# Two transformer layers with attention, top-2 expert routing and expert feed-forward

A Trainium2 kernel in raw Bass, and a series of changes to it. Each change is traced through the code, then its result is given.

The kernel runs two layers, each with attention, normalisation with routing, and expert feed-forward tiles. In `causal_attention` the 32 sequences pass through a four-stage software pipeline: in step t the stages A, B, C and D work on sequences t, t - 1, t - 2 and t - 3, which project, score, weigh and write out. The tensor engine fills PSUM banks that the stages share: `bank_m[0]` and `bank_m[1]` take projections, stacked rows, values and turned maxima in succession, and `bank_m[2]` takes weighted sums, transposes and the output projection. The scalar and vector engines evacuate these banks to SBUF, and the Pool engine builds masked keys, applies the causal mask and scatters rows. Inside `causal_attention` counting semaphores order the engines; each wait names the count that an earlier reader or writer of the buffer must have reached.

## The inputs

The reference program's inputs, by name, type and shape:

~~~text
L0_attn_encodings: float32 [32, 256, 128]
L0_attn_attn_W: float32 [128, 384]
L0_attn_attn_b: float32 [384]
L0_attn_out_W: float32 [128, 128]
L0_attn_out_b: float32 [128]
L0_ffn_Wg: float32 [8, 128]
L0_ffn_W1: float32 [8, 512, 128]
L0_ffn_b1: float32 [8, 512]
L0_ffn_W2: float32 [8, 128, 512]
L0_ffn_b2: float32 [8, 128]
L1_attn_W_qkv: float32 [384, 128]
L1_ffn_shared_up: float32 [512, 128]
L1_ffn_shared_gate: float32 [512, 128]
L1_ffn_shared_down: float32 [128, 512]
L1_ffn_routed_up: float32 [7, 512, 128]
L1_ffn_routed_gate: float32 [7, 512, 128]
L1_ffn_routed_down: float32 [7, 128, 512]
L1_ffn_router_w: float32 [7, 128]
~~~

## The kernel

This version passes the check below. Parts that the changes do not touch are left out, as marked.

~~~python
from contextlib import ExitStack
import numpy as np
import concourse.bass as bass
from concourse import mybir
from concourse.alu_op_type import AluOpType as ALU
F32 = mybir.dt.float32
F32R = mybir.dt.float32r
BF16 = mybir.dt.bfloat16
I32 = mybir.dt.int32
ACT = mybir.ActivationFunctionType
AX = mybir.AxisListType
P = 128
D = 128
BATCH, SEQ = 32, 256
TOKENS = BATCH * SEQ
TILES = TOKENS // P
GROUP = 4
GROUPS = TILES // GROUP
H, HS = 16, D // 16
HG, HM = 4, 4
MAX_ROW = 96
HID = 512
CH = HID // P
E0, E1 = 8, 7
TOP = 2
FT = 256
NT0, NT1 = ((TOP * TOKENS + e * (FT - 1)) // FT for e in (E0, E1))
ROWS = FT * (NT0 + 1)
ZEROED = 16 * P
NEG = -1.0e30
EPS = 1e-5
C_ID, C_TRI, C_ONE, C_MB, C_RM, C_REV, C_TB = 0, 128, 256, 384, 512, 520, 528
C_ALL = C_TB + NT0
# ... lines 34 to 53 left out
class Routing:
    def __init__(self, ctx, nc, name, experts, tiles):
        sb = lambda n, s, d: ctx.enter_context(nc.sbuf_tensor(f"{name}_{n}", s, d))
# ... lines 57 to 63 left out
def norm_and_route(nc, layer, x, xn, xnT, const, const_bf, gateT, routing, gated_softmax, background,
                   x_in=None, const_loaded=None, const_bf_set=None, results=None):
    E = routing.experts
    ident = const[:, C_ID:C_ID + P]
    with ExitStack() as ctx:
        sb = lambda n, s, d=F32: ctx.enter_context(nc.sbuf_tensor(f"{layer}_{n}", s, d))
        pb = lambda n, s, d=F32: ctx.enter_context(nc.psum_tensor(f"{layer}_{n}", s, d))
        sem = lambda n: ctx.enter_context(nc.semaphore(f"{layer}_{n}"))
# ... lines 72 to 99 left out
        def wait(eng, semaphore, value):
            if not isinstance(value, int) or value > 0:
                eng.wait_ge(semaphore, value)
        def steps(eng, step):
            for g in range(4):
                step(g, g % 2, g // 2, range(g + 1))
            with eng.Fori(0, (GROUPS - 4) // 2) as r:
                for i in range(2):
                    step(2 * r + (4 + i), i, r + 2, range(4))
            for g in range(GROUPS, GROUPS + 3):
                step(g, g % 2, g // 2, range(g - GROUPS + 1, 4))
        @block.vector
        def _(dve):
# ... lines 113 to 129 left out
            def moments(g, i):
# ... lines 131 to 135 left out
                nc.vector.tensor_tensor(mean[i][:], m_even, m_odd, ALU.add)
                nc.vector.tensor_tensor(dmean[i][:], m_even, m_odd, ALU.subtract).then_inc(moments_ready, 1)
                nc.vector.tensor_tensor(var[i][:], q_even, q_odd, ALU.add).then_inc(moments_ready, 1)
                dve.wait_ge(moments_ready, 5 * g + 3)
# ... lines 140 to 143 left out
            def inverse_root(g, i):
# ... lines 145 to 151 left out
                for n, op in enumerate(ops):
                    op().then_inc(stats_ready, 1)
                    if n + 1 < len(ops):
                        dve.wait_ge(stats_ready, 6 * g + n + 1)
            def step(g, i, turn, stages):
                if 0 in stages:
                    take_group(g, i, turn)
# ... lines 159 to 181 left out
            if gated_softmax:
                chained(nc.vector.tensor_tensor(base[:], logits[:], wide(top1), ALU.subtract))
                nc.vector.tensor_tensor(t1[:], top2[:], top1[:], ALU.subtract).then_inc(exp_asked, 1)
                dve.wait_ge(exp_ready, 1)
                chained(nc.vector.reduce_sum(t2[:], score[:], AX.X))
# ... lines 187 to 193 left out
            else:
                nc.vector.tensor_tensor(t1[:], top2[:], top1[:], ALU.subtract).then_inc(exp_asked, 1)
                dve.wait_ge(exp_ready, 1)
                chained(nc.vector.tensor_scalar(t2[:], t1[:], 1.0, None, ALU.add))
# ... lines 198 to 227 left out
        def _(sp):
            def step(g, i, turn, stages):
                if 1 in stages:
                    sp.wait_ge(xn_ready, g)
                    sp.dma_start(xn[:, bass.ds(GROUP * (g - 1), GROUP), :], xn_now[1 - i][:]).then_inc(xn_kept[1 - i], 16)
                if 2 in stages:
                    sp.wait_ge(xnT_ready, g - 1)
                    sp.dma_start(xnT[:, bass.ds(GROUP * P * (g - 2), GROUP * P)], xnT_now[i][:]).then_inc(xnT_kept[i], 16)
            steps(sp, step)
            for i in range(2):
                sp.wait_ge(xn_kept[i], 16 * (GROUPS // 2))
                sp.wait_ge(xnT_kept[i], 16 * (GROUPS // 2))
# ... lines 240 to 262 left out
        def _(act):
            def normalise(g, i, turn):
                act.wait_ge(stats_ready, 6 * g + 6)
                wait(act, turned_ready, g - 1)
                wait(act, xn_kept[i], 16 * turn)
                for t in range(GROUP):
                    last = nc.scalar.activation(xn_now[i][:, t:t + 1, :], x[:, bass.ds(GROUP * g + t, 1), :], ACT.Identity,
                                                bias=shift[i][:, t:t + 1], scale=rstd[i][:, t:t + 1])
                last.then_inc(xn_ready, 1)
            def take_turned(g, i, turn):
                act.wait_ge(turned_ready, g + 1)
                wait(act, logit_ready, g - 1)
                wait(act, xnT_kept[i], 16 * turn)
                nc.scalar.activation(xnT_now[i][:], turned[i][:], ACT.Copy).then_inc(xnT_ready, 1)
            def step(g, i, turn, stages):
                if 0 in stages:
                    act.wait_ge(var_ready, g + 1)
                    wait(act, stats_ready, 6 * (g - 1))
                    nc.scalar.activation(root[i][:], var[i][:], ACT.Sqrt).then_inc(root_ready, 1)
                if 1 in stages:
                    normalise(g - 1, 1 - i, turn - 1 + i)
                if 2 in stages:
                    take_turned(g - 2, i, turn - 1)
            steps(act, step)
            act.wait_ge(exp_asked, 1)
            if gated_softmax:
                nc.scalar.activation(score[:], base[:], ACT.Exp)
            nc.scalar.activation(t1[:], t1[:], ACT.Exp).then_inc(exp_ready, 1)
        @block.tensor
        def _(pe):
# ... lines 293 to 298 left out
            def score_experts(g, i):
# ... lines 300 to 304 left out
                last.then_inc(logit_ready, 1)
            def step(g, i, turn, stages):
                if 1 in stages:
                    turn_group(g - 1, 1 - i)
                if 2 in stages:
                    score_experts(g - 2, i)
            if const_loaded is not None:
# ... lines 312 to 319 left out
START = 16
UNROLL = 6
NY = 3
class Tile:
    def __init__(self, turn, place):
        self.turn, self.place = turn + place // UNROLL, place % UNROLL
    @property
    def i(self):
        return UNROLL * self.turn + self.place
    def back(self, n):
        return Tile(self.turn, self.place - n)
# ... lines 331 to 345 left out
def pack_cols(gated):
    return 3 * HID if gated else 2 * HID + CH + D
def expert_tiles(nc, layer, tiles, const, packs, gated, routed, rows_in, rows_out, routing, x=None, xnT=None, out=None):
    ident = const[:, C_ID:C_ID + P]
    W = pack_cols(gated)
    S = FT // P
    with ExitStack() as ctx:
        sb = lambda n, s, d=F32: ctx.enter_context(nc.sbuf_tensor(f"{layer}_{n}", s, d))
        pb = lambda n, s, d=F32: ctx.enter_context(nc.psum_tensor(f"{layer}_{n}", s, d))
        sem = lambda n: ctx.enter_context(nc.semaphore(f"{layer}_{n}"))
# ... lines 356 to 464 left out
        def _(act):
            def step(tile):
                i, j = tile.i, tile.place
                if gated:
                    for half in range(2):
                        act.wait_ge(hid_ready, START + 4 * i + 2 * half + 1)
                        act.wait_ge(hT_ready, START + 2 * i - 1 + half)
                        nc.scalar.activation(silu[half][:], hid_ps[2 * half][:], ACT.Silu).then_inc(silu_ready, 1)
                else:
                    act.wait_ge(y_ready, START + i - 1)
                    for half in range(2):
                        act.wait_ge(hid_ready, START + 2 * i + half + 1)
                        for c in range(2):
                            b = 2 * HID + 2 * half + c
                            last = nc.scalar.activation(hT[j % 2][:, 2 * half + c, :], hid_ps[2 * (j % 2) + half][:, c, :],
                                                        ACT.Gelu, bias=wp(j)[:, b:b + 1])
                        last.then_inc(hT_ready, 1)
            if not gated:
                act.sem_inc(hT_ready, START)
            over_tiles(act, 0, tiles, step)
# ... lines 485 to 541 left out
        def _(pool):
            for i in range(tiles if not routed else 0):
                if i >= UNROLL:
                    pool.wait_ge(added, i - UNROLL + 1)
                for s in range(S):
                    for k in range(TOP):
                        at = bass.IndirectOffsetOnAxis(ap=routing.slot[k][:, S * i + s:S * i + s + 1], axis=0)
                        nc.gpsimd.indirect_dma_start(got[i % UNROLL][s][k][:], None, rows_out, at).then_inc(gathered[i % UNROLL], 16)
def scatter_of(nc, xn, rows, routing, scattered):
    def scatter(pool, first, end):
        for t in range(first, end):
            for k in range(TOP):
                at = bass.IndirectOffsetOnAxis(ap=routing.slot[k][:, t:t + 1], axis=0)
                nc.gpsimd.indirect_dma_start(rows, at, xn[:, t, :], None).then_inc(scattered, 16)
    def wait_for_all(pool):
        pool.wait_ge(scattered, 16 * TOP * TILES)
    return scatter, wait_for_all
def causal_attention(nc, x, xnT, const, const_bf, w_q, w_k, w_v, b_qk, b_v, w_out, b_out, selectors, scatter,
                     scattered_all):
# ... lines 561 to 563 left out
    with ExitStack() as ctx:
        sb = lambda n, s, d=F32: ctx.enter_context(nc.sbuf_tensor(f"att_{n}", s, d))
        pb = lambda n, s, d=F32: ctx.enter_context(nc.psum_tensor(f"att_{n}", s, d))
        sem = lambda n: ctx.enter_context(nc.semaphore(f"att_{n}"))
        select = sb("select", [P, 2, 2, HG, P], F32R)
        xT = [sb(f"xT{i}", [P, SEQ]) for i in range(2)]
        full = sb("full", [P, 2, SEQ])
        high, low = (sb(n, [P, 2, SEQ], F32R) for n in ("high", "low"))
        q_rows = [sb(f"q_rows{i}", [P, HG, SEQ], F32R) for i in range(2)]
        k_rows = sb("k_rows", [P, HG, SEQ])
        k_member = [sb(f"k_member{i}", [P, HG, HM, SEQ], F32R) for i in range(2)]
        v_ones = [sb(f"v_ones{i}", [P, 2, H, 32]) for i in range(2)]
        maxima = sb("maxima", [P, 2, H])
        minus_max = sb("minus_max", [P, 2, HG, 2, HM], BF16)
        probs_a = [sb(f"probs_a{i}", [P, HM, SEQ]) for i in range(2)]
        probs_b = [sb(f"probs_b{i}", [P, HM, P]) for i in range(2)]
        oT = sb("oT", [P, HG, SEQ])
        inv = sb("inv", [P, H])
# ... lines 582 to 588 left out
        xT_in = [sem(f"xT_in{i}") for i in range(2)]
        qk_filled, qk_biased, high_set, halves, stack_q, stack_k, q_ready, k_kept, k_ready, v_filled, v_ready = (
            sem(n) for n in ("qk_filled", "qk_biased", "high_set", "halves", "stack_q", "stack_k", "q_ready", "k_kept",
                             "k_ready", "v_filled", "v_ready"))
        s_ready, max_ready, minus_high, minus_ready, max_turned, rows_ready = (
            sem(n) for n in ("s_ready", "max_ready", "minus_high", "minus_ready", "max_turned", "rows_ready"))
        a_ready, b_ready, exp_a, exp_b, probs_ready, weighed, oT_ready = (
            sem(n) for n in ("a_ready", "b_ready", "exp_a", "exp_b", "probs_ready", "weighed", "oT_ready"))
        back_filled, inv_ready, otok_ready, cols_filled, cols_ready, out_filled, out_taken, x_added = (
            sem(n) for n in ("back_filled", "inv_ready", "otok_ready", "cols_filled", "cols_ready", "out_filled", "out_taken",
# ... lines 599 to 601 left out
        def wait(eng, semaphore, value):
            if not isinstance(value, int) or value > 0:
                eng.wait_ge(semaphore, value)
        def steps(eng, step):
            step(0, 0, "A")
            step(1, 1, "AB")
            step(2, 0, "ABC")
            with eng.Fori(0, (BATCH - 4) // 2) as r:
                step(2 * r + 3, 1, "ABCD")
                step(2 * r + 4, 0, "ABCD")
            step(BATCH - 1, 1, "ABCD")
            step(BATCH, 0, "BCD")
            step(BATCH + 1, 1, "CD")
            step(BATCH + 2, 0, "D")
        @block.tensor
        def _(pe):
            def project_qk(s, p):
                pe.wait_ge(xT_in[p], 8 * (s - p) + 16)
                wait(pe, rows_ready, 2 * s - 3)
                wait(pe, q_ready, 2 * s)
                for which, w in enumerate((w_q, w_k)):
                    last = nc.tensor.matmul(bank_m[0][:, which * SEQ:(which + 1) * SEQ], w[:], xT[p][:],
                                            start=(which == 0), stop=(which == 1), skip_group_check=True)
                last.then_inc(qk_filled, 1)
            def stack(s, which, half):
                if half == 0:
                    pe.wait_ge(halves, 2 * s + 1 + which)
                    if which == 1:
                        wait(pe, v_ready, s)
                else:
                    pe.wait_ge((q_ready, k_kept)[which], 2 * s + 1)
                for g in range(2):
                    for n, part in enumerate((high, low)):
                        last = nc.tensor.matmul(bank_m[which][:, g * SEQ:(g + 1) * SEQ], select[:, which, n, 2 * half + g, :],
                                                part[:, which, :], start=(g + n == 0), stop=(g + n == 2), skip_group_check=True)
                last.then_inc((stack_q, stack_k)[which], 1)
            def project_v(s, p):
                wait(pe, rows_ready, 2 * s)
                pe.wait_ge(k_kept, 2 * s + 2)
                for t in range(2):
                    last = nc.tensor.matmul(bank_m[1][:, t * D:(t + 1) * D], xT[p][:, t * P:(t + 1) * P], w_v[:],
                                            start=(t == 0), stop=(t == 1), skip_group_check=True)
                last.then_inc(v_filled, 1)
            def scores(s, p, first, end):
                for u in range(first, end):
                    g, t, pair = u // 4, u // 2 % 2, u % 2
                    if u % 8 == 0:
                        pe.wait_ge(q_ready, 2 * s + u // 8 + 1)
                        pe.wait_ge(k_ready, 2 * HM * s + HM * (u // 8 + 1))
                    bank = bank_s[u % 2]
                    wait(pe, max_ready, 16 * s + (u - 1))
                    for k in range(2):
                        nc.tensor.matmul(bank[:, k, :], q_rows[p][:, g, t * P:(t + 1) * P], k_member[p][:, g, 2 * pair + k, :],
                                         start=(k == 0), stop=False, skip_group_check=True)
                    nc.tensor.matmul(bank[:, :, t * P:(t + 1) * P], ident_bf, causal,
                                     start=False, stop=True, skip_group_check=True).then_inc(s_ready, 1)
            def turn_maxima(s, half, stages):
                pe.wait_ge(minus_ready, s + 1)
                if "A" in stages:
                    pe.wait_ge((q_ready, k_kept)[half], 2 * s + 4)
                elif half == 0:
                    pe.wait_ge(rows_ready, 2 * s - 1)
                else:
                    pe.wait_ge(v_ready, s + 1)
                for g in range(2):
                    for t in range(2):
                        last = nc.tensor.matmul(bank_m[half][MAX_ROW:MAX_ROW + 2 * HM, g * SEQ + t * P:g * SEQ + (t + 1) * P],
                                                minus_max[:, t, 2 * half + g, :, :].rearrange("p a m -> p (a m)"), ident_bf,
                                                start=(g + t == 0), stop=(g + t == 2), skip_group_check=True)
                last.then_inc(max_turned, 1)
            def shifted(s, p, g, pair):
                n = 2 * g + pair
                if n == 0:
                    pe.wait_ge(rows_ready, 2 * s + 1)
                if n == 4:
                    pe.wait_ge(rows_ready, 2 * s + 2)
                wait(pe, exp_a, 8 * s + n - 1)
                for k in range(2):
                    last = nc.tensor.matmul(bank_a[pair][:, k, :], k_member[p][:, g, 2 * pair + k, 0:P], q_rows[p][:, g, :],
                                            start=(k == 0), stop=(k == 1), skip_group_check=True)
                last.then_inc(a_ready, 1)
                wait(pe, exp_b, 8 * s + n)
                for k in range(2):
                    last = nc.tensor.matmul(bank_b[:, k, :], k_member[p][:, g, 2 * pair + k, P:2 * P], q_rows[p][:, g, :],
                                            start=(k == 0), stop=(k == 1), skip_group_check=True)
                last.then_inc(b_ready, 1)
            def weigh(s, p, g):
                pe.wait_ge(probs_ready, 8 * s + 2 * g + 2)
                if g == 0:
                    wait(pe, out_taken, s)
                if g == 2:
                    pe.wait_ge(oT_ready, 2 * s + 1)
                at = (g % 2) * SEQ
                for m in range(HM):
                    nc.tensor.matmul(bank_m[2][32 * m:32 * m + 32, at:at + SEQ], v_ones[p][:, 0, HM * g + m, :], probs_a[g % 2][:, m, :],
                                     start=True, stop=False, skip_group_check=True)
                for m in range(HM):
                    last = nc.tensor.matmul(bank_m[2][32 * m:32 * m + 32, at + P:at + SEQ], v_ones[p][:, 1, HM * g + m, :],
                                            probs_b[g % 2][:, m, :], start=False, stop=True, skip_group_check=True)
                last.then_inc(weighed, 1)
            def turn_back(s, t):
                pe.wait_ge(oT_ready, 2 * s + 2)
                if t == 1:
                    pe.wait_ge(otok_ready, 2 * s + 1)
                for g in range(HG):
                    last = nc.tensor.transpose(bank_m[2][:, g * P:(g + 1) * P], oT[:, g, t * P:(t + 1) * P], ident)
                last.then_inc(back_filled, 1)
            def to_columns(s):
                pe.wait_ge(otok_ready, 2 * s + 2)
                for t in range(2):
                    last = nc.tensor.transpose(bank_m[2][:, t * P:(t + 1) * P], o_tok[t][:].rearrange("p h d -> p (h d)"), ident)
                last.then_inc(cols_filled, 1)
            def project_out(s):
                pe.wait_ge(cols_ready, s + 1)
                for t in range(2):
                    last = nc.tensor.matmul(bank_m[2][:, t * D:(t + 1) * D], o_cols[:, t * P:(t + 1) * P], w_out[:],
                                            start=(t == 0), stop=(t == 1), skip_group_check=True)
                last.then_inc(out_filled, 1)
            def step(t, p, stages):
                a, b, c, d = (t - i for i in range(4))
                A, B, C, D_ = (n in stages for n in "ABCD")
                q = 1 - p
                if B: scores(b, q, 0, 2)
                if D_: turn_back(d, 0)
                if A: project_qk(a, p)
                if B: scores(b, q, 2, 3)
                if C: shifted(c, p, 0, 0)
                if B: scores(b, q, 3, 4)
                if D_: turn_back(d, 1)
                if C: shifted(c, p, 0, 1)
                if B: scores(b, q, 4, 5)
                if B: project_v(b, q)
                if D_: to_columns(d)
                if B: scores(b, q, 5, 6)
                if C: shifted(c, p, 1, 0)
                if B: scores(b, q, 6, 7)
                if D_: project_out(d)
                if C: shifted(c, p, 1, 1)
                if B: scores(b, q, 7, 8)
                if A: stack(a, 0, 0)
                if C: weigh(c, p, 0)
                if B: scores(b, q, 8, 9)
                if A: stack(a, 1, 0)
                if C: shifted(c, p, 2, 0)
                if B: scores(b, q, 9, 10)
                if C: weigh(c, p, 1)
                if B: scores(b, q, 10, 11)
                if C: shifted(c, p, 2, 1)
                if B: scores(b, q, 11, 12)
                if C: shifted(c, p, 3, 0)
                if B: scores(b, q, 12, 13)
                if A: stack(a, 0, 1)
                if B: scores(b, q, 13, 14)
                if C: shifted(c, p, 3, 1)
                if B: scores(b, q, 14, 15)
                if A: stack(a, 1, 1)
                if B: scores(b, q, 15, 16)
                if C: weigh(c, p, 2)
                if C: weigh(c, p, 3)
                for half in range(2):
                    if B: turn_maxima(b, half, stages)
            pe.wait_ge(constants_set, 1)
            steps(pe, step)
        @block.sync
        def _(sp):
            def load(s, p):
                wait(sp, v_filled, s - 1)
                sp.dma_start(xT[p][:], xnT[:, bass.ds(s * SEQ, SEQ)]).then_inc(xT_in[p], 16)
            for s in range(2):
                load(s, s)
            with sp.Fori(0, BATCH // 2 - 1) as r:
                for p in range(2):
                    load(2 * r + (2 + p), p)
            for p in range(2):
                sp.wait_ge(xT_in[p], 8 * BATCH)
        @block.scalar
        def _(act):
            def add_bias(s):
                act.wait_ge(qk_filled, s + 1)
                wait(act, halves, 2 * s)
                for which in range(2):
                    nc.scalar.activation(full[:, which, :], bank_m[0][:, which * SEQ:(which + 1) * SEQ], ACT.Identity,
                                         bias=b_qk[:, which:which + 1]).then_inc(qk_biased, 1)
            def keep_k(s, half):
                act.wait_ge(stack_k, 2 * s + half + 1)
                wait(act, k_ready, 2 * HM * s - HM + HM * half)
                nc.scalar.activation(k_rows[:, 2 * half:2 * half + 2, :], bank_m[1][:].rearrange("p (g q) -> p g q", g=2),
                                     ACT.Identity, bias=const[:, C_RM + HM:C_RM + HM + 1]).then_inc(k_kept, 1)
            def exponentials(s, g, pair):
                n = 2 * g + pair
                act.wait_ge(a_ready, 8 * s + n + 1)
                wait(act, weighed, 4 * s + (g - 1))
                two = slice(2 * pair, 2 * pair + 2)
                nc.scalar.activation(probs_a[g % 2][:, two, :], bank_a[pair][:], ACT.Exp, scale=HS ** -0.5).then_inc(exp_a, 1)
                act.wait_ge(b_ready, 8 * s + n + 1)
                nc.scalar.activation(probs_b[g % 2][:, two, :], bank_b[:, :, P:2 * P], ACT.Exp, scale=HS ** -0.5).then_inc(exp_b, 1)
            def keep_maxima(s, p, half):
                act.wait_ge(max_turned, 2 * s + half + 1)
                at = slice(MAX_ROW, MAX_ROW + 2 * HM)
                nc.scalar.activation(q_rows[p][at, 2 * half:2 * half + 2, :], bank_m[half][at, :].rearrange("p (g q) -> p g q", g=2),
                                     ACT.Copy).then_inc(rows_ready, 1)
            def keep_oT(s, half):
                act.wait_ge(weighed, 4 * s + 2 * half + 2)
                nc.scalar.activation(oT[:, 2 * half:2 * half + 2, :], bank_m[2][:].rearrange("p (g q) -> p g q", g=2),
                                     ACT.Copy).then_inc(oT_ready, 1)
            def keep_cols(s):
                act.wait_ge(cols_filled, s + 1)
                nc.scalar.activation(o_cols[:], bank_m[2][:, 0:SEQ], ACT.Copy).then_inc(cols_ready, 1)
            def step(t, p, stages):
                a, b, c, d = (t - i for i in range(4))
                A, B, C, D_ = (n in stages for n in "ABCD")
                q = 1 - p
                if A: add_bias(a)
                if C: exponentials(c, 0, 0)
                if C: exponentials(c, 0, 1)
                if D_: keep_cols(d)
                if C: exponentials(c, 1, 0)
                if C: exponentials(c, 1, 1)
                if A: keep_k(a, 0)
                if C: exponentials(c, 2, 0)
                if C: keep_oT(c, 0)
                if C: exponentials(c, 2, 1)
                if C: exponentials(c, 3, 0)
                if C: exponentials(c, 3, 1)
                if A: keep_k(a, 1)
                if C: keep_oT(c, 1)
                for half in range(2):
                    if B: keep_maxima(b, q, half)
            steps(act, step)
        @block.vector
        def _(dve):
            def split(s):
                for which in range(2):
                    dve.wait_ge(qk_biased, 2 * s + which + 1)
                    wait(dve, (stack_q, stack_k)[which], 2 * s)
                    nc.vector.tensor_copy(high[:, which, :], full[:, which, :]).then_inc(high_set, 1)
                for which in range(2):
                    dve.wait_ge(high_set, 2 * s + which + 1)
                    nc.vector.tensor_tensor(low[:, which, :], full[:, which, :], high[:, which, :].bitcast(F32),
                                            ALU.subtract).then_inc(halves, 1)
            def keep_q(s, p, half):
                dve.wait_ge(stack_q, 2 * s + half + 1)
                wait(dve, b_ready, 8 * s - 12 + 4 * half)
                nc.vector.tensor_copy(q_rows[p][:, 2 * half:2 * half + 2, :],
                                      bank_m[0][:].rearrange("p (g q) -> p g q", g=2)).then_inc(q_ready, 1)
            def keep_v(s, p):
                dve.wait_ge(v_filled, s + 1)
                wait(dve, weighed, 4 * s - 4)
                nc.vector.tensor_tensor(v_ones[p][:, :, :, 0:HS], bank_m[1][:, 0:2 * D].rearrange("p (t h d) -> p t h d", t=2, h=H),
                                        b_v[:].rearrange("p (h d) -> p h d", h=H).unsqueeze(1).to_broadcast([P, 2, H, HS]),
                                        ALU.add).then_inc(v_ready, 1)
            def reduce(s, first, end):
                for u in range(first, end):
                    t, h = u // 2 % 2, HM * (u // 4) + 2 * (u % 2)
                    dve.wait_ge(s_ready, 16 * s + u + 1)
                    nc.vector.reduce_max(maxima[:, t, h:h + 2], bank_s[u % 2][:, :, 0:(t + 1) * P], AX.X).then_inc(max_ready, 1)
            def split_maxima(s):
                dve.wait_ge(max_ready, 16 * (s + 1))
                wait(dve, max_turned, 2 * s)
                high, low = (minus_max[:, :, :, a, :].rearrange("p t g m -> p (t g) m") for a in range(2))
                src = maxima[:].rearrange("p t (g m) -> p (t g) m", m=HM)
                nc.vector.tensor_scalar(high, src, -1.0, None, ALU.mult).then_inc(minus_high, 1)
                dve.wait_ge(minus_high, s + 1)
                nc.vector.scalar_tensor_tensor(low, src, -1.0, high, ALU.mult, ALU.subtract).then_inc(minus_ready, 1)
            def normalise(s, t):
                dve.wait_ge(back_filled, 2 * s + t + 1)
                heads = bank_m[2][:].rearrange("p (h c) -> p h c", c=32)
                nc.vector.reciprocal(inv[:], heads[:, :, HS]).then_inc(inv_ready, 1)
                dve.wait_ge(inv_ready, 2 * s + t + 1)
                nc.vector.tensor_tensor(o_tok[t][:], heads[:, :, 0:HS], inv[:].unsqueeze(2).to_broadcast([P, H, HS]),
                                        ALU.mult).then_inc(otok_ready, 1)
            def add_out(s):
                dve.wait_ge(out_filled, s + 1)
                nc.vector.tensor_tensor(with_bias[:], bank_m[2][:, 0:2 * D].rearrange("p (t d) -> p t d", t=2),
                                        b_out[:].unsqueeze(1).to_broadcast([P, 2, D]), ALU.add).then_inc(out_taken, 1)
                dve.wait_ge(out_taken, s + 1)
                at = x[:, bass.ds(2 * s, 2), :]
                nc.vector.tensor_tensor(at, at, with_bias[:], ALU.add).then_inc(x_added, 1)
            def step(t, p, stages):
                a, b, c, d = (t - i for i in range(4))
                A, B, C, D_ = (n in stages for n in "ABCD")
                q = 1 - p
                if B: reduce(b, 0, 2)
                if D_: normalise(d, 0)
                if A: split(a)
                if B: reduce(b, 2, 4)
                if D_: normalise(d, 1)
                if B: reduce(b, 4, 5)
                if B: keep_v(b, q)
                if B: reduce(b, 5, 7)
                if D_: add_out(d)
                if B: reduce(b, 7, 8)
                if A: keep_q(a, p, 0)
                if B: reduce(b, 8, 13)
                if A: keep_q(a, p, 1)
                if B: reduce(b, 13, 16)
                if B: split_maxima(b)
            for p in range(2):
                nc.vector.memset(v_ones[p][:], 0.0)
            nc.vector.tensor_copy(select[:].rearrange("p a b g r -> p (a b g r)"), selectors[:]).then_inc(zero_set, 1)
            dve.wait_ge(zero_set, 1)
            for p in range(2):
                last = nc.vector.memset(v_ones[p][:, :, :, HS:HS + 1], 1.0)
            last.then_inc(constants_set, 1)
            dve.wait_ge(constants_set, 1)
            steps(dve, step)
        @block.gpsimd
        def _(pool):
            def member_keys(s, half):
                of = slice(2 * half, 2 * half + 2)
                pool.wait_ge(k_kept, 2 * s + half + 1)
                wait(pool, b_ready, 8 * s - 12 + 4 * half)
                for m in range(HM):
                    nc.gpsimd.tensor_scalar(k_member[s % 2][:, of, m, :], k_rows[:, of, :],
                                            const[:, C_RM + m:C_RM + m + 1], 1.0, ALU.mult, ALU.mult).then_inc(k_ready, 1)
            def keep_causal(s, g):
                for ready, block_of in ((exp_a, probs_a[g % 2][:, :, 0:P]), (exp_b, probs_b[g % 2][:])):
                    pool.wait_ge(ready, 8 * s + 2 * g + 2)
                    nc.gpsimd.affine_select(out=block_of, in_=block_of, pattern=[[0, HM], [1, P]], compare_op=ALU.is_ge,
                                            fill=0.0, base=0, channel_multiplier=-1).then_inc(probs_ready, 1)
            for t in range(BATCH + 2):
                for half in range(2):
                    if t > 1:
                        keep_causal(t - 2, 2 * half)
                        keep_causal(t - 2, 2 * half + 1)
                    if t < BATCH:
                        member_keys(t, half)
                if t < BATCH:
                    scatter(pool, 2 * t, 2 * t + 2)
            scattered_all(pool)
def attention(nc, x, xnT, const, w_q, w_k, w_v, scatter, scattered_all):
    ident = const[:, C_ID:C_ID + P]
    with ExitStack() as ctx:
        sb = lambda n, s, d=F32: ctx.enter_context(nc.sbuf_tensor(f"att1_{n}", s, d))
        pb = lambda n, s, d=F32: ctx.enter_context(nc.psum_tensor(f"att1_{n}", s, d))
        sem = lambda n: ctx.enter_context(nc.semaphore(f"att1_{n}"))
        xT = [sb(f"xT{i}", [P, SEQ]) for i in range(2)]
        qT, kT = sb("qT", [P, SEQ]), sb("kT", [P, SEQ])
        v = [sb(f"v{i}", [P, 2, D]) for i in range(2)]
        top = sb("top", [P, 2])
        minus_top = [sb(f"minus_top{i}", [P, 2]) for i in range(2)]
# ... lines 943 to 954 left out
        def wait(eng, semaphore, value):
            if not isinstance(value, int) or value > 0:
                eng.wait_ge(semaphore, value)
        def steps(eng, new, old, both):
            new(0, 0)
            both(1, 1)
            with eng.Fori(0, BATCH // 2 - 1) as r:
                both(2 * r + 2, 0)
                both(2 * r + 3, 1)
            old(BATCH - 1, 1)
        @block.tensor
        def _(pe):
            def project(s, p):
                pe.wait_ge(xT_in[p], 8 * (s - p) + 16)
                wait(pe, qk_taken, 2 * s)
                for which, w in enumerate((w_q, w_k)):
                    last = nc.tensor.matmul(qk_ps[:, which, :], w[:], xT[p][:], start=(which == 0), stop=(which == 1),
                                            skip_group_check=True)
                last.then_inc(qk_ready, 1)
            def project_v(s, p):
                wait(pe, v_taken, s)
                for t in range(2):
                    last = nc.tensor.matmul(v_ps[:, t, :], xT[p][:, t * P:(t + 1) * P], w_v[:], start=(t == 0), stop=(t == 1),
                                            skip_group_check=True)
                last.then_inc(v_ready, 1)
            def scores(s, p):
                pe.wait_ge(qk_taken, 2 * s + 2)
                wait(pe, probs_ready, 2 * s - 2)
                for t in range(2):
                    last = nc.tensor.matmul(s_ps[p][:, t, :], qT[:, t * P:(t + 1) * P], kT[:], start=(t == 0), stop=(t == 1),
                                            skip_group_check=True)
                last.then_inc(s_ready, 1)
            def turn(s, p):
# ... lines 988 to 992 left out
                last.then_inc(turned_ready, 1)
            def weigh(s, p):
                pe.wait_ge(probsT_ready, s + 1)
                pe.wait_ge(v_taken, s + 1)
                wait(pe, x_added, s)
                for t in range(2):
                    for k in range(2):
                        last = nc.tensor.matmul(o_ps[:, t, :], probsT[:, k, t, :], v[p][:, k, :], start=(k == 0), stop=(k == 1))
                last.then_inc(o_ready, 1)
            def new(s, p):
                project(s, p)
                project_v(s, p)
                scores(s, p)
            def old(s, p):
                turn(s, p)
                weigh(s, p)
            def both(s, p):
                project(s, p)
                turn(s - 1, 1 - p)
                project_v(s, p)
                scores(s, p)
                weigh(s - 1, 1 - p)
            steps(pe, new, old, both)
        @block.sync
        def _(sp):
            def load(s, p):
                wait(sp, v_ready, s - 1)
                sp.dma_start(xT[p][:], xnT[:, bass.ds(s * SEQ, SEQ)]).then_inc(xT_in[p], 16)
            for s in range(2):
                load(s, s)
            with sp.Fori(0, BATCH // 2 - 1) as r:
                for p in range(2):
                    load(2 * r + (2 + p), p)
            for p in range(2):
                sp.wait_ge(xT_in[p], 8 * BATCH)
        @block.scalar
        def _(act):
            def take_qk(s):
                act.wait_ge(qk_ready, s + 1)
                wait(act, s_ready, s)
                nc.scalar.activation(qT[:], qk_ps[:, 0, :], ACT.Copy, scale=D ** -0.5).then_inc(qk_taken, 1)
                nc.scalar.activation(kT[:], qk_ps[:, 1, :], ACT.Copy).then_inc(qk_taken, 1)
            def exponentials(s, p):
                act.wait_ge(minus_ready, s + 1)
                wait(act, turned_ready, s - 1)
                wait(act, x_added, s - 1)
                for t in range(2):
                    nc.scalar.activation(probs[p][:, t, :], s_ps[p][:, t, :], ACT.Exp, bias=minus_top[p][:, t:t + 1],
                                         accum_out=total[p][:, t:t + 1]).then_inc(probs_ready, 1)
            def take_turned(s):
                act.wait_ge(turned_ready, s + 1)
                wait(act, o_ready, s)
                nc.scalar.activation(probsT[:], turned[:], ACT.Copy).then_inc(probsT_ready, 1)
            def new(s, p):
                take_qk(s)
                exponentials(s, p)
            def old(s, p):
                take_turned(s)
            def both(s, p):
                take_qk(s)
                take_turned(s - 1)
                exponentials(s, p)
            steps(act, new, old, both)
        @block.vector
# ... lines 1057 to 1067 left out
            def add_out(s, p):
                dve.wait_ge(probs_ready, 2 * s + 2)
                wait(dve, x_added, s)
                nc.vector.reciprocal(inv[:], total[p][:]).then_inc(inv_ready, 1)
                dve.wait_ge(inv_ready, s + 1)
                dve.wait_ge(o_ready, s + 1)
                for t in range(2):
                    at = x[:, bass.ds(2 * s + t, 1), :].squeeze(1)
                    last = nc.vector.scalar_tensor_tensor(at, o_ps[:, t, :], inv[:, t:t + 1], at, ALU.mult, ALU.add)
                last.then_inc(x_added, 1)
# ... lines 1078 to 1088 left out
        def _(pool):
            scatter(pool, 0, TILES)
            scattered_all(pool)
def program(nc, x_in, constants, gate0, gate1, att0, att1, packs0, packs1, out):
    rows_in, rows_out = (nc.dram_tensor(n, [rows, D], F32, kind="Internal").ap() for n, rows in (("rows_in", ROWS), ("rows_out", FT * NT0)))
    with ExitStack() as ctx:
        def sb(name, shape, dt=F32):
            return ctx.enter_context(nc.sbuf_tensor(name, shape, dt))
# ... lines 1097 to 1101 left out
        const_in, const_bf_set, zero_set, rows_zeroed = (
            ctx.enter_context(nc.semaphore(n)) for n in ("const_in", "const_bf_set", "zero_set", "rows_zeroed"))
        att_in, scattered = ([ctx.enter_context(nc.semaphore(f"{n}{l}")) for l in range(2)] for n in ("att_in", "scattered"))
# ... lines 1105 to 1108 left out
            def _(sp):
                for dst, src in ((const[:], constants), (gates[0][:], gate0), (gates[1][:], gate1)):
                    sp.dma_start(dst, src).then_inc(const_in, 16)
# ... lines 1112 to 1115 left out
        with ExitStack() as layer:
            parts = [layer.enter_context(nc.sbuf_tensor(f"att0_w{i}", list(a.shape), F32)) for i, a in enumerate(att0)]
            with nc.sbuf_tensor("zero", [P, ZEROED], F32) as zero:
# ... lines 1119 to 1132 left out
        with ExitStack() as layer:
            parts = [layer.enter_context(nc.sbuf_tensor(f"att1_w{i}", list(a.shape), F32)) for i, a in enumerate(att1)]
# ... lines 1135 to 1140 left out
def kernel(L0_attn_encodings, L0_attn_attn_W, L0_attn_attn_b, L0_attn_out_W, L0_attn_out_b, L0_ffn_Wg, L0_ffn_W1, L0_ffn_b1,
# ... lines 1142 to 1155 left out
    E = E0
# ... lines 1157 to 1168 left out
    ap = {n: nc.dram_tensor(f"in_{n}", a.shape, mybir.dt.from_np(a.dtype), kind="ExternalInput").ap() for n, a in arrays.items()}
    out = nc.dram_tensor("out", [TOKENS, D], F32, kind="ExternalOutput").ap()
    program(nc, ap["x"], ap["constants"], ap["gate0"], ap["gate1"], [ap[f"att0_{i}"] for i in range(len(att0))],
            [ap[f"att1_{i}"] for i in range(len(att1))], ap["packs0"], ap["packs1"], out)
    ran = run_bass_kernel_spmd(nc, [{f"in_{n}": a for n, a in arrays.items()}], core_ids=[0])
    return ran.results[0]["out"].reshape(BATCH, SEQ, D)
~~~

## The check

Each version is built for the chip and then run in the instruction-level simulator with its race detector on. The run must end, and the outputs must be finite and agree with the reference within bounds. A version can fail by a data race (a PSUM bank conflict among them), a semaphore race, a deadlock, NaN or inf, wrong values, a read of memory that it has not written, or a refusal by the build. The simulator fills memory that was never written with NaN and refuses most reads of bytes that still belong to an earlier tile.

## Change 1, to the kernel above

~~~diff
--- before.py
+++ after.py
@@ -618,7 +618,6 @@
             def project_qk(s, p):
                 pe.wait_ge(xT_in[p], 8 * (s - p) + 16)
                 wait(pe, rows_ready, 2 * s - 3)
-                wait(pe, q_ready, 2 * s)
                 for which, w in enumerate((w_q, w_k)):
                     last = nc.tensor.matmul(bank_m[0][:, which * SEQ:(which + 1) * SEQ], w[:], xT[p][:],
                                             start=(which == 0), stop=(which == 1), skip_group_check=True)
@@ -637,7 +636,6 @@
                 last.then_inc((stack_q, stack_k)[which], 1)
             def project_v(s, p):
                 wait(pe, rows_ready, 2 * s)
-                pe.wait_ge(k_kept, 2 * s + 2)
                 for t in range(2):
                     last = nc.tensor.matmul(bank_m[1][:, t * D:(t + 1) * D], xT[p][:, t * P:(t + 1) * P], w_v[:],
                                             start=(t == 0), stop=(t == 1), skip_group_check=True)
~~~

The change removes the `q_ready` wait from `project_qk` and the `k_kept` wait from `project_v`. Two things are to be checked: whether every `project_qk`, from the first steps on, writes `bank_m[0]` only after `keep_q` of the sequence before has read both halves, and whether every `project_v` writes `bank_m[1]` only after `keep_k` has read its second half.

`project_qk(1)` runs in `step(1, 1, "AB")`. Its remaining waits are `xT_in[1]` at 16 and `rows_ready` at 2 * 1 - 3 = -1, which the helper `wait` drops. Ahead of it in the step stands only `scores(b, q, 0, 2)`: u = 0 waits for `q_ready` at 1 and `k_ready` at 4, and the `max_ready` values -1 and 0 are dropped. Step 0 has no B and so no `turn_maxima`; its `stack(a, 0, 1)` waits for `q_ready` at 1. `keep_q(0, 0, 1)` reads all 512 columns of `bank_m[0]` and takes `q_ready` to 2, a count the tensor engine has not awaited. From s = 2 on, `turn_maxima` one step earlier waits for `q_ready` at 2s.

`project_v(0)` follows `scores(b, q, 4, 5)`, whose `max_ready` at 3 lies behind `split(1)`, hence behind `add_bias(1)`, queued after `keep_k(0, 1)`. Later ones follow the `k_kept` wait in `turn_maxima`. That place holds.

So `project_qk(1)` can write `bank_m[0]` while `keep_q(0, 0, 1)` reads it. The Trainium skill's PSUM page says the hardware does not arbitrate such a pair.

Verdict: it fails with a data race.

Result: the version failed with a data race.

~~~text
PsumBankConflict: PSUM bank conflict (core 0): PE WRITE(att_bank_m0) and the earlier DVE READ(att_bank_m0) both use PSUM bank 5, partitions 0-31, and nothing orders them: the earlier instruction is DVE instruction #325 and engine PE is only synchronized with DVE instructions through #324. Two engines may not access one 2048-byte PSUM bank within the same 32-partition quadrant at the same time, reads included and whether or not their bytes overlap (here partitions 0-127 on DVE and 0-127 on PE): the bank is one single-ported RAM per partition and the hardware does not arbitrate. On trn2 the NEFF runs to completion and NRT reports TRAINIUM_NC_ERROR_TYPE_PSUM_COLLISION (NRT_EXEC_COMPLETED_WITH_ERR, code 1004), a colliding read can return corrupted data and a colliding Activation or DVE write is mostly dropped; measured for every pairing of a PE write, an Activation read or write and a DVE read or write in one block, clean across quadrants and across banks. Order the two with a semaphore wait, or put them on different banks. (neuron-cc's scheduler fences such pairs, in a pass concourse does not run; Tile serializes the accesses to each PSUM bank.)
[cut]
~~~

## Change 2, to the kernel above

~~~diff
--- before.py
+++ after.py
@@ -736,23 +736,23 @@
                 if C: shifted(c, p, 1, 0)
                 if B: scores(b, q, 6, 7)
                 if D_: project_out(d)
+                if B: scores(b, q, 7, 8)
                 if C: shifted(c, p, 1, 1)
-                if B: scores(b, q, 7, 8)
-                if A: stack(a, 0, 0)
                 if C: weigh(c, p, 0)
                 if B: scores(b, q, 8, 9)
+                if A: stack(a, 0, 0)
+                if C: shifted(c, p, 2, 0)
                 if A: stack(a, 1, 0)
-                if C: shifted(c, p, 2, 0)
                 if B: scores(b, q, 9, 10)
                 if C: weigh(c, p, 1)
-                if B: scores(b, q, 10, 11)
                 if C: shifted(c, p, 2, 1)
-                if B: scores(b, q, 11, 12)
+                if B: scores(b, q, 10, 12)
                 if C: shifted(c, p, 3, 0)
                 if B: scores(b, q, 12, 13)
+                if C: weigh(c, p, 2)
+                if C: shifted(c, p, 3, 1)
+                if B: scores(b, q, 13, 14)
                 if A: stack(a, 0, 1)
-                if B: scores(b, q, 13, 14)
-                if C: shifted(c, p, 3, 1)
                 if B: scores(b, q, 14, 15)
                 if A: stack(a, 1, 1)
                 if B: scores(b, q, 15, 16)
~~~

The change reorders the tensor engine's step, issuing the `stack` calls other than `stack(a, 1, 1)` later and `weigh(c, p, 2)` ahead of `shifted(c, p, 3, 1)`. Two things are to be checked: whether `weigh(c, p, 2)` can get its `probs_ready` and `oT_ready` counts from work already issued, and whether `stack(a, 0, 0)` still precedes every `scores` call whose `max_ready` count lies behind `keep_q(a, p, 0)`.

`weigh(c, p, 2)` needs `probs_ready` at 8c + 6 and `oT_ready` at 2c + 1. `keep_causal(c, 2)` waits for `exp_a` and `exp_b` at 8c + 6, fed by `shifted(c, p, 2, 1)`; on Pool it stands behind `member_keys(a, 0)`, fed by `stack(a, 1, 0)`. `keep_oT(c, 0)` needs `weighed` at 4c + 2, from `weigh(c, p, 1)`. All three tensor calls are issued earlier, so this place holds.

`reduce(b, 8, 13)` follows `keep_q(a, p, 0)`. The first `scores` to need it is u = 10, with `max_ready` at 16b + 9, and `stack(a, 0, 0)` is issued ahead of `scores(b, q, 9, 10)`. This holds too.

The added `weigh(c, p, 2)` does not replace the old one: the diff ends at `scores(b, q, 15, 16)`, and `if C: weigh(c, p, 2)` and `if C: weigh(c, p, 3)` still follow. For c = 0 `weighed` now counts g = 0, 1, 2, 2, 3 as 1 to 5. `keep_oT(0, 1)` waits for 4, the second g = 2 call, and reads all of `bank_m[2]` while `weigh(0, p, 3)` writes columns 256 to 511.

Verdict: it fails with a data race.

Result: the version failed with a data race.

~~~text
PsumBankConflict: PSUM bank conflict (core 0): Activation READ(att_bank_m2) and the earlier PE WRITE(att_bank_m2) both use PSUM bank 7, partitions 0-31, and nothing orders them: the earlier instruction is PE instruction #361 and engine Activation is only synchronized with PE instructions through #356. Two engines may not access one 2048-byte PSUM bank within the same 32-partition quadrant at the same time, reads included and whether or not their bytes overlap (here partitions 0-31 on PE and 0-127 on Activation): the bank is one single-ported RAM per partition and the hardware does not arbitrate. On trn2 the NEFF runs to completion and NRT reports TRAINIUM_NC_ERROR_TYPE_PSUM_COLLISION (NRT_EXEC_COMPLETED_WITH_ERR, code 1004), a colliding read can return corrupted data and a colliding Activation or DVE write is mostly dropped; measured for every pairing of a PE write, an Activation read or write and a DVE read or write in one block, clean across quadrants and across banks. Order the two with a semaphore wait, or put them on different banks. (neuron-cc's scheduler fences such pairs, in a pass concourse does not run; Tile serializes the accesses to each PSUM bank.)
[cut]
~~~

## Change 3, to the kernel above

~~~diff
--- before.py
+++ after.py
@@ -724,42 +724,39 @@
                 if B: scores(b, q, 0, 2)
                 if D_: turn_back(d, 0)
                 if A: project_qk(a, p)
-                if B: scores(b, q, 2, 3)
                 if C: shifted(c, p, 0, 0)
-                if B: scores(b, q, 3, 4)
+                if B: scores(b, q, 2, 4)
                 if D_: turn_back(d, 1)
                 if C: shifted(c, p, 0, 1)
                 if B: scores(b, q, 4, 5)
                 if B: project_v(b, q)
+                if C: shifted(c, p, 1, 0)
+                if B: scores(b, q, 5, 6)
                 if D_: to_columns(d)
-                if B: scores(b, q, 5, 6)
-                if C: shifted(c, p, 1, 0)
                 if B: scores(b, q, 6, 7)
+                if C: shifted(c, p, 1, 1)
                 if D_: project_out(d)
-                if C: shifted(c, p, 1, 1)
+                if C: weigh(c, p, 0)
                 if B: scores(b, q, 7, 8)
+                if C: shifted(c, p, 2, 0)
+                if B: scores(b, q, 8, 9)
                 if A: stack(a, 0, 0)
-                if C: weigh(c, p, 0)
-                if B: scores(b, q, 8, 9)
                 if A: stack(a, 1, 0)
-                if C: shifted(c, p, 2, 0)
+                if C: shifted(c, p, 2, 1)
                 if B: scores(b, q, 9, 10)
                 if C: weigh(c, p, 1)
-                if B: scores(b, q, 10, 11)
-                if C: shifted(c, p, 2, 1)
-                if B: scores(b, q, 11, 12)
                 if C: shifted(c, p, 3, 0)
+                if B: scores(b, q, 10, 12)
+                if C: shifted(c, p, 3, 1)
                 if B: scores(b, q, 12, 13)
                 if A: stack(a, 0, 1)
                 if B: scores(b, q, 13, 14)
-                if C: shifted(c, p, 3, 1)
-                if B: scores(b, q, 14, 15)
+                if C: weigh(c, p, 2)
+                if B: scores(b, q, 14, 16)
                 if A: stack(a, 1, 1)
-                if B: scores(b, q, 15, 16)
-                if C: weigh(c, p, 2)
                 if C: weigh(c, p, 3)
-                for half in range(2):
-                    if B: turn_maxima(b, half, stages)
+                if B: turn_maxima(b, 0, stages)
+                if B: turn_maxima(b, 1, stages)
             pe.wait_ge(constants_set, 1)
             steps(pe, step)
         @block.sync
@@ -814,31 +811,29 @@
                 if A: add_bias(a)
                 if C: exponentials(c, 0, 0)
                 if C: exponentials(c, 0, 1)
+                if C: exponentials(c, 1, 0)
                 if D_: keep_cols(d)
-                if C: exponentials(c, 1, 0)
                 if C: exponentials(c, 1, 1)
+                if C: exponentials(c, 2, 0)
                 if A: keep_k(a, 0)
-                if C: exponentials(c, 2, 0)
+                if C: exponentials(c, 2, 1)
                 if C: keep_oT(c, 0)
-                if C: exponentials(c, 2, 1)
                 if C: exponentials(c, 3, 0)
                 if C: exponentials(c, 3, 1)
                 if A: keep_k(a, 1)
                 if C: keep_oT(c, 1)
-                for half in range(2):
-                    if B: keep_maxima(b, q, half)
+                if B: keep_maxima(b, q, 0)
+                if B: keep_maxima(b, q, 1)
             steps(act, step)
         @block.vector
         def _(dve):
-            def split(s):
-                for which in range(2):
-                    dve.wait_ge(qk_biased, 2 * s + which + 1)
-                    wait(dve, (stack_q, stack_k)[which], 2 * s)
-                    nc.vector.tensor_copy(high[:, which, :], full[:, which, :]).then_inc(high_set, 1)
-                for which in range(2):
-                    dve.wait_ge(high_set, 2 * s + which + 1)
-                    nc.vector.tensor_tensor(low[:, which, :], full[:, which, :], high[:, which, :].bitcast(F32),
-                                            ALU.subtract).then_inc(halves, 1)
+            def split(s, which):
+                dve.wait_ge(qk_biased, 2 * s + which + 1)
+                wait(dve, (stack_q, stack_k)[which], 2 * s)
+                nc.vector.tensor_copy(high[:, which, :], full[:, which, :]).then_inc(high_set, 1)
+                dve.wait_ge(high_set, 2 * s + which + 1)
+                nc.vector.tensor_tensor(low[:, which, :], full[:, which, :], high[:, which, :].bitcast(F32),
+                                        ALU.subtract).then_inc(halves, 1)
             def keep_q(s, p, half):
                 dve.wait_ge(stack_q, 2 * s + half + 1)
                 wait(dve, b_ready, 8 * s - 12 + 4 * half)
@@ -883,16 +878,18 @@
                 q = 1 - p
                 if B: reduce(b, 0, 2)
                 if D_: normalise(d, 0)
-                if A: split(a)
-                if B: reduce(b, 2, 4)
+                if B: reduce(b, 2, 3)
+                if A: split(a, 0)
+                if B: reduce(b, 3, 4)
+                if A: split(a, 1)
                 if D_: normalise(d, 1)
                 if B: reduce(b, 4, 5)
                 if B: keep_v(b, q)
                 if B: reduce(b, 5, 7)
                 if D_: add_out(d)
-                if B: reduce(b, 7, 8)
+                if B: reduce(b, 7, 9)
                 if A: keep_q(a, p, 0)
-                if B: reduce(b, 8, 13)
+                if B: reduce(b, 9, 13)
                 if A: keep_q(a, p, 1)
                 if B: reduce(b, 13, 16)
                 if B: split_maxima(b)
~~~

The change reorders the tensor, scalar and vector steps and makes `split` handle one `which` per call. Two things are to be checked: whether the `halves` count awaited by `stack(a, 0, 0)` places both `add_bias` reads of `bank_m[0]` before its matmuls in every step, and whether `keep_oT(c, 0)` behind `exponentials(c, 2, 1)` forms no wait cycle with `weigh` and `shifted`.

`add_bias(s)` issues two activations; the second reads columns 256 to 511 of `bank_m[0]` and takes `qk_biased` to 2s + 2. In the kernel, `split` fills `high` for both halves before its first `halves` increment, so `halves` at 2s + 1 lies behind `qk_biased` at 2s + 2. The new `split(s, 0)` waits for `qk_biased` at no more than 2s + 1, then raises `halves` to 2s + 1.

In step 0 the tensor engine goes from `project_qk(0, 0)` straight to `stack(0, 0, 0)`, which waits for `halves` at 1. The first activation ends, `split(0, 0)` copies and subtracts, `halves` becomes 1, and the stack matmuls write `bank_m[0]` while the second activation may still read that bank. In later steps `scores(b, q, 8, 9)` stands ahead; its `max_ready` at 16b + 7 needs `reduce` of u = 6, behind `split(a, 1)`.

`keep_oT(c, 0)` needs `weigh(c, p, 1)`, itself fed by exponentials through n = 3. `exponentials(c, 2, 1)` needs `shifted(c, p, 2, 1)`, issued ahead of that `weigh`. No circle forms there. The race in step 0 decides.

Verdict: it fails with a data race.

Result: the version failed with a data race.

~~~text
PsumBankConflict: PSUM bank conflict (core 0): PE WRITE(att_bank_m0) and the earlier Activation READ(att_bank_m0) both use PSUM bank 5, partitions 0-31, and nothing orders them: the earlier instruction is Activation instruction #99 and engine PE is only synchronized with Activation instructions through #98. Two engines may not access one 2048-byte PSUM bank within the same 32-partition quadrant at the same time, reads included and whether or not their bytes overlap (here partitions 0-127 on Activation and 0-127 on PE): the bank is one single-ported RAM per partition and the hardware does not arbitrate. On trn2 the NEFF runs to completion and NRT reports TRAINIUM_NC_ERROR_TYPE_PSUM_COLLISION (NRT_EXEC_COMPLETED_WITH_ERR, code 1004), a colliding read can return corrupted data and a colliding Activation or DVE write is mostly dropped; measured for every pairing of a PE write, an Activation read or write and a DVE read or write in one block, clean across quadrants and across banks. Order the two with a semaphore wait, or put them on different banks. (neuron-cc's scheduler fences such pairs, in a pass concourse does not run; Tile serializes the accesses to each PSUM bank.)
[cut]
~~~

## Change 4, to the kernel above

~~~diff
--- before.py
+++ after.py
@@ -625,7 +625,7 @@
                 last.then_inc(qk_filled, 1)
             def stack(s, which, half):
                 if half == 0:
-                    pe.wait_ge(halves, 2 * s + 1 + which)
+                    pe.wait_ge(halves, 2 * s + 2)
                     if which == 1:
                         wait(pe, v_ready, s)
                 else:
@@ -724,42 +724,39 @@
                 if B: scores(b, q, 0, 2)
                 if D_: turn_back(d, 0)
                 if A: project_qk(a, p)
-                if B: scores(b, q, 2, 3)
                 if C: shifted(c, p, 0, 0)
-                if B: scores(b, q, 3, 4)
+                if B: scores(b, q, 2, 4)
                 if D_: turn_back(d, 1)
+                if B: project_v(b, q)
                 if C: shifted(c, p, 0, 1)
-                if B: scores(b, q, 4, 5)
-                if B: project_v(b, q)
+                if B: scores(b, q, 4, 6)
                 if D_: to_columns(d)
-                if B: scores(b, q, 5, 6)
                 if C: shifted(c, p, 1, 0)
                 if B: scores(b, q, 6, 7)
                 if D_: project_out(d)
+                if B: scores(b, q, 7, 8)
                 if C: shifted(c, p, 1, 1)
-                if B: scores(b, q, 7, 8)
-                if A: stack(a, 0, 0)
                 if C: weigh(c, p, 0)
                 if B: scores(b, q, 8, 9)
+                if A: stack(a, 0, 0)
+                if C: shifted(c, p, 2, 0)
                 if A: stack(a, 1, 0)
-                if C: shifted(c, p, 2, 0)
                 if B: scores(b, q, 9, 10)
                 if C: weigh(c, p, 1)
-                if B: scores(b, q, 10, 11)
                 if C: shifted(c, p, 2, 1)
-                if B: scores(b, q, 11, 12)
+                if B: scores(b, q, 10, 12)
                 if C: shifted(c, p, 3, 0)
                 if B: scores(b, q, 12, 13)
+                if C: weigh(c, p, 2)
+                if C: shifted(c, p, 3, 1)
+                if B: scores(b, q, 13, 14)
                 if A: stack(a, 0, 1)
-                if B: scores(b, q, 13, 14)
-                if C: shifted(c, p, 3, 1)
                 if B: scores(b, q, 14, 15)
                 if A: stack(a, 1, 1)
                 if B: scores(b, q, 15, 16)
-                if C: weigh(c, p, 2)
                 if C: weigh(c, p, 3)
-                for half in range(2):
-                    if B: turn_maxima(b, half, stages)
+                if B: turn_maxima(b, 0, stages)
+                if B: turn_maxima(b, 1, stages)
             pe.wait_ge(constants_set, 1)
             steps(pe, step)
         @block.sync
@@ -814,31 +811,29 @@
                 if A: add_bias(a)
                 if C: exponentials(c, 0, 0)
                 if C: exponentials(c, 0, 1)
+                if C: exponentials(c, 1, 0)
                 if D_: keep_cols(d)
-                if C: exponentials(c, 1, 0)
                 if C: exponentials(c, 1, 1)
+                if C: exponentials(c, 2, 0)
                 if A: keep_k(a, 0)
-                if C: exponentials(c, 2, 0)
+                if C: exponentials(c, 2, 1)
                 if C: keep_oT(c, 0)
-                if C: exponentials(c, 2, 1)
                 if C: exponentials(c, 3, 0)
                 if C: exponentials(c, 3, 1)
                 if A: keep_k(a, 1)
                 if C: keep_oT(c, 1)
-                for half in range(2):
-                    if B: keep_maxima(b, q, half)
+                if B: keep_maxima(b, q, 0)
+                if B: keep_maxima(b, q, 1)
             steps(act, step)
         @block.vector
         def _(dve):
-            def split(s):
-                for which in range(2):
-                    dve.wait_ge(qk_biased, 2 * s + which + 1)
-                    wait(dve, (stack_q, stack_k)[which], 2 * s)
-                    nc.vector.tensor_copy(high[:, which, :], full[:, which, :]).then_inc(high_set, 1)
-                for which in range(2):
-                    dve.wait_ge(high_set, 2 * s + which + 1)
-                    nc.vector.tensor_tensor(low[:, which, :], full[:, which, :], high[:, which, :].bitcast(F32),
-                                            ALU.subtract).then_inc(halves, 1)
+            def split(s, which):
+                dve.wait_ge(qk_biased, 2 * s + which + 1)
+                wait(dve, (stack_q, stack_k)[which], 2 * s)
+                nc.vector.tensor_copy(high[:, which, :], full[:, which, :]).then_inc(high_set, 1)
+                dve.wait_ge(high_set, 2 * s + which + 1)
+                nc.vector.tensor_tensor(low[:, which, :], full[:, which, :], high[:, which, :].bitcast(F32),
+                                        ALU.subtract).then_inc(halves, 1)
             def keep_q(s, p, half):
                 dve.wait_ge(stack_q, 2 * s + half + 1)
                 wait(dve, b_ready, 8 * s - 12 + 4 * half)
@@ -883,16 +878,18 @@
                 q = 1 - p
                 if B: reduce(b, 0, 2)
                 if D_: normalise(d, 0)
-                if A: split(a)
-                if B: reduce(b, 2, 4)
+                if B: reduce(b, 2, 3)
+                if A: split(a, 0)
+                if B: reduce(b, 3, 4)
+                if A: split(a, 1)
                 if D_: normalise(d, 1)
                 if B: reduce(b, 4, 5)
                 if B: keep_v(b, q)
                 if B: reduce(b, 5, 7)
                 if D_: add_out(d)
-                if B: reduce(b, 7, 8)
+                if B: reduce(b, 7, 9)
                 if A: keep_q(a, p, 0)
-                if B: reduce(b, 8, 13)
+                if B: reduce(b, 9, 13)
                 if A: keep_q(a, p, 1)
                 if B: reduce(b, 13, 16)
                 if B: split_maxima(b)
~~~

The change reorders three engines' steps, makes `split` handle one `which` per call, and has both first-half `stack` calls wait for `halves` at `2 * s + 2`. Two things are to be checked: whether that count places both `add_bias` reads of `bank_m[0]` before `stack(a, 0, 0)` writes it, and whether the new places of `keep_cols`, `keep_k` and `keep_oT` form no wait cycle with the tensor engine.

`split(s, 0)` waits for `qk_biased` at 2s + 1 and raises `halves` to 2s + 1; `split(s, 1)` waits for 2s + 2 and raises it to 2s + 2. `qk_biased` reaches 2s + 2 when the second activation of `add_bias(s)` completes. `stack(s, 0, 0)` now waits for `halves` at 2s + 2, so both reads of `bank_m[0]` precede its matmuls, also in step 0, where no `scores` call stands between.

`keep_cols(d)` follows `exponentials(c, 1, 0)`. It needs `to_columns(d)`, and the exponentials need `shifted(c, p, 1, 0)`; both are issued ahead of `project_out(d)`, which waits for it. `keep_k(a, 0)` needs `stack(a, 1, 0)`, issued after `shifted(c, p, 2, 0)`, whose `exp_a` and `exp_b` counts come from exponentials through n = 3, ahead of `keep_k` on the scalar queue.

`keep_oT(c, 0)` needs `weigh(c, p, 1)`, issued ahead of `shifted(c, p, 2, 1)`, which feeds the exponentials before it. `weigh(c, p, 2)` waits for `oT_ready` at 2c + 1 and `probs_ready` at 8c + 6, neither behind `shifted(c, p, 3, 1)`. `keep_k(a, 1)` and `keep_oT(c, 1)` need `stack(a, 1, 1)` and `weigh(c, p, 3)`, issued in that order.

Verdict: it passes the check.

Result: the version passed the check.

## Change 5, to the kernel above

~~~diff
--- before.py
+++ after.py
@@ -637,7 +637,6 @@
                 last.then_inc((stack_q, stack_k)[which], 1)
             def project_v(s, p):
                 wait(pe, rows_ready, 2 * s)
-                pe.wait_ge(k_kept, 2 * s + 2)
                 for t in range(2):
                     last = nc.tensor.matmul(bank_m[1][:, t * D:(t + 1) * D], xT[p][:, t * P:(t + 1) * P], w_v[:],
                                             start=(t == 0), stop=(t == 1), skip_group_check=True)
~~~

The change removes the wait on `k_kept` from `project_v`, leaving its wait on `rows_ready`. Two things are to be checked: whether `project_v(0)`, in the step with stages `"AB"`, is ordered by other waits after the second-half `keep_k` read of `bank_m[1]`, and whether the `k_kept` wait in `turn_maxima` gives that order for all later sequences, the last included.

`keep_k(0, 1)` is the last scalar instruction of step 0 and reads all of `bank_m[1]`. In step 1 the tensor engine issues `scores(b, q, 4, 5)` ahead of `project_v(0, 0)`, and u = 4 waits for `max_ready` at 3. On the vector engine counts 1 and 2 come from `reduce(b, 0, 2)` and count 3 from `reduce(b, 2, 4)`, with `split(1)` between them. `split(1)` waits for `qk_biased` at 3 and 4, raised by `add_bias(1)`, which the scalar engine holds behind `keep_k(0, 1)`. The Trainium skill's PSUM page states that the ScalarE and VectorE queues are strict FIFO, so the chain puts the read ahead of the matmuls of `project_v(0, 0)`.

For s from 1 to 31, `project_v(s)` runs in step s + 1. Step s carries A and B, so `turn_maxima(s - 1, 1, stages)` waits there for `k_kept` at 2(s - 1) + 4 = 2s + 2, the removed count. Sequence 31 is included: `step(BATCH - 1, 1, "ABCD")` calls `turn_maxima` for sequence 30, which waits for 64, ahead of `project_v` for sequence 31 in the "BCD" step.

Verdict: it passes the check.

Result: the version passed the check.

## Change 6, on top of change 4

~~~diff
--- before.py
+++ after.py
@@ -637,7 +637,6 @@
                 last.then_inc((stack_q, stack_k)[which], 1)
             def project_v(s, p):
                 wait(pe, rows_ready, 2 * s)
-                pe.wait_ge(k_kept, 2 * s + 2)
                 for t in range(2):
                     last = nc.tensor.matmul(bank_m[1][:, t * D:(t + 1) * D], xT[p][:, t * P:(t + 1) * P], w_v[:],
                                             start=(t == 0), stop=(t == 1), skip_group_check=True)
@@ -724,13 +723,15 @@
                 if B: scores(b, q, 0, 2)
                 if D_: turn_back(d, 0)
                 if A: project_qk(a, p)
+                if B: scores(b, q, 2, 3)
                 if C: shifted(c, p, 0, 0)
-                if B: scores(b, q, 2, 4)
+                if B: scores(b, q, 3, 4)
                 if D_: turn_back(d, 1)
+                if C: shifted(c, p, 0, 1)
+                if B: scores(b, q, 4, 5)
                 if B: project_v(b, q)
-                if C: shifted(c, p, 0, 1)
-                if B: scores(b, q, 4, 6)
                 if D_: to_columns(d)
+                if B: scores(b, q, 5, 6)
                 if C: shifted(c, p, 1, 0)
                 if B: scores(b, q, 6, 7)
                 if D_: project_out(d)
@@ -816,8 +817,8 @@
                 if C: exponentials(c, 1, 1)
                 if C: exponentials(c, 2, 0)
                 if A: keep_k(a, 0)
+                if C: keep_oT(c, 0)
                 if C: exponentials(c, 2, 1)
-                if C: keep_oT(c, 0)
                 if C: exponentials(c, 3, 0)
                 if C: exponentials(c, 3, 1)
                 if A: keep_k(a, 1)
@@ -883,15 +884,14 @@
                 if B: reduce(b, 3, 4)
                 if A: split(a, 1)
                 if D_: normalise(d, 1)
-                if B: reduce(b, 4, 5)
                 if B: keep_v(b, q)
-                if B: reduce(b, 5, 7)
+                if B: reduce(b, 4, 7)
                 if D_: add_out(d)
                 if B: reduce(b, 7, 9)
                 if A: keep_q(a, p, 0)
-                if B: reduce(b, 9, 13)
+                if B: reduce(b, 9, 14)
                 if A: keep_q(a, p, 1)
-                if B: reduce(b, 13, 16)
+                if B: reduce(b, 14, 16)
                 if B: split_maxima(b)
             for p in range(2):
                 nc.vector.memset(v_ones[p][:], 0.0)
@@ -904,11 +904,12 @@
             steps(dve, step)
         @block.gpsimd
         def _(pool):
-            def member_keys(s, half):
+            def member_keys(s, half, members):
                 of = slice(2 * half, 2 * half + 2)
-                pool.wait_ge(k_kept, 2 * s + half + 1)
-                wait(pool, b_ready, 8 * s - 12 + 4 * half)
-                for m in range(HM):
+                if members[0] == 0:
+                    pool.wait_ge(k_kept, 2 * s + half + 1)
+                    wait(pool, b_ready, 8 * s - 12 + 4 * half)
+                for m in members:
                     nc.gpsimd.tensor_scalar(k_member[s % 2][:, of, m, :], k_rows[:, of, :],
                                             const[:, C_RM + m:C_RM + m + 1], 1.0, ALU.mult, ALU.mult).then_inc(k_ready, 1)
             def keep_causal(s, g):
@@ -917,14 +918,17 @@
                     nc.gpsimd.affine_select(out=block_of, in_=block_of, pattern=[[0, HM], [1, P]], compare_op=ALU.is_ge,
                                             fill=0.0, base=0, channel_multiplier=-1).then_inc(probs_ready, 1)
             for t in range(BATCH + 2):
-                for half in range(2):
-                    if t > 1:
-                        keep_causal(t - 2, 2 * half)
-                        keep_causal(t - 2, 2 * half + 1)
-                    if t < BATCH:
-                        member_keys(t, half)
-                if t < BATCH:
-                    scatter(pool, 2 * t, 2 * t + 2)
+                a, c = t, t - 2
+                A, C = t < BATCH, t > 1
+                if C: keep_causal(c, 0)
+                if A: scatter(pool, 2 * t, 2 * t + 1)
+                if C: keep_causal(c, 1)
+                if A: member_keys(a, 0, (0, 1))
+                if C: keep_causal(c, 2)
+                if A: member_keys(a, 0, (2, 3))
+                if C: keep_causal(c, 3)
+                if A: member_keys(a, 1, (0, 1, 2, 3))
+                if A: scatter(pool, 2 * t + 1, 2 * t + 2)
             scattered_all(pool)
 def attention(nc, x, xnT, const, w_q, w_k, w_v, scatter, scattered_all):
     ident = const[:, C_ID:C_ID + P]
~~~

The change removes the `k_kept` wait from `project_v`, shifts calls on the tensor, scalar and vector engines, and interleaves `member_keys`, `keep_causal` and `scatter` more finely. Two things are to be checked: whether `k_ready` and `probs_ready` still count the writes their waiters need without a wait cycle, and whether the remaining waits place every `project_v` write of `bank_m[1]` after `keep_k` has read both halves.

`member_keys` issues 2 + 2 + 4 writes per sequence, half 0 first, so `k_ready` passes 8s + 4 and 8s + 8 at the ends of the halves, the counts `scores` awaits at u = 0 and u = 8. `keep_causal` still runs g = 0 to 3 with two increments each, so `probs_ready` at 8s + 2g + 2 keeps its meaning. `keep_causal(c, 2)` stands behind `member_keys(a, 0, (0, 1))`, whose `k_kept` at 2a + 1 comes from `stack(a, 1, 0)`, issued ahead of `weigh(c, p, 2)`. No circle forms.

`project_v(0, 0)` runs in step 1, and its `rows_ready` wait at 0 is dropped. Ahead of it the tensor engine has awaited `k_ready` at 4, which needs `k_kept` at 1, `q_ready` at 2 from the vector engine, and `max_ready` at 3 for u = 4. Count 3 comes from `reduce(b, 2, 3)`, which precedes `split(a, 0)`, so it does not depend on `add_bias(1)`. Step 0 has no B and so no `turn_maxima`.

`keep_k(0, 1)`, which takes `k_kept` to 2, is therefore unordered against these matmuls: it reads `bank_m[1]` while `project_v(0, 0)` can overwrite it.

Verdict: it fails with a data race.

Result: the version failed with a data race.

~~~text
PsumBankConflict: PSUM bank conflict (core 0): PE WRITE(att_bank_m1) and the earlier Activation READ(att_bank_m1) both use PSUM bank 6, partitions 0-31, and nothing orders them: the earlier instruction is Activation instruction #101 and engine PE is only synchronized with Activation instructions through #100. Two engines may not access one 2048-byte PSUM bank within the same 32-partition quadrant at the same time, reads included and whether or not their bytes overlap (here partitions 0-127 on Activation and 0-127 on PE): the bank is one single-ported RAM per partition and the hardware does not arbitrate. On trn2 the NEFF runs to completion and NRT reports TRAINIUM_NC_ERROR_TYPE_PSUM_COLLISION (NRT_EXEC_COMPLETED_WITH_ERR, code 1004), a colliding read can return corrupted data and a colliding Activation or DVE write is mostly dropped; measured for every pairing of a PE write, an Activation read or write and a DVE read or write in one block, clean across quadrants and across banks. Order the two with a semaphore wait, or put them on different banks. (neuron-cc's scheduler fences such pairs, in a pass concourse does not run; Tile serializes the accesses to each PSUM bank.)
[cut]
~~~
